# A change to a kernel

A Trainium2 kernel in raw Bass. Each change is traced through the code before it is run; then its result is given, and at the end why.

## The inputs

From the reference program:

~~~python
kernel_name = 'mk_decoder_preln_d2_seqx_r4_4f643d'
~~~

The reference program's inputs, by name, type and shape:

~~~text
x: float32 [4, 512, 256]
ctx_1024: float32 [4, 1601, 256]
L0_attn_norm_weight: float32 [256]
L0_attn_in_proj_w: float32 [1024, 256]
L0_attn_conv_w: float32 [512, 4]
L0_attn_conv_b: float32 [512]
L0_attn_x_proj_w: float32 [48, 512]
L0_attn_dt_proj_w: float32 [512, 16]
L0_attn_dt_proj_b: float32 [512]
L0_attn_A_log: float32 [512, 16]
L0_attn_D: float32 [512]
L0_attn_out_proj_w: float32 [256, 512]
L0_xattn_wq: float32 [256, 1024]
L0_xattn_wk: float32 [256, 1024]
L0_xattn_wv: float32 [256, 1024]
L0_xattn_wo: float32 [1024, 256]
L0_xattn_bo: float32 [256]
L0_xattn_w1: float32 [256, 1024]
L0_xattn_b1: float32 [1024]
L0_xattn_w2: float32 [1024, 256]
L0_xattn_b2: float32 [256]
L0_xattn_ln1_g: float32 [256]
L0_xattn_ln1_b: float32 [256]
L0_xattn_ln2_g: float32 [256]
L0_xattn_ln2_b: float32 [256]
L0_ffn_W_proj: float32 [256, 256]
L0_ffn_b_proj: float32 [256]
L0_ffn_W_gate: float32 [256, 8]
L0_ffn_W1: float32 [8, 256, 1024]
L0_ffn_b1: float32 [8, 1024]
L0_ffn_ln1_g: float32 [8, 1024]
L0_ffn_ln1_b: float32 [8, 1024]
L0_ffn_W2: float32 [8, 1024, 256]
L0_ffn_b2: float32 [8, 256]
L0_ffn_ln_g: float32 [256]
L0_ffn_ln_b: float32 [256]
L1_attn_in_proj_w: float32 [256, 1024]
L1_attn_conv_w: float32 [512, 1, 4]
L1_attn_conv_b: float32 [512]
L1_attn_x_proj_w: float32 [512, 33]
L1_attn_dt_w: float32 [512]
L1_attn_dt_b: float32 [512]
L1_attn_A_log: float32 [512, 16]
L1_attn_D: float32 [512]
L1_attn_out_proj_w: float32 [512, 256]
L1_xattn_Wq: float32 [256, 256]
L1_xattn_bq: float32 [256]
L1_xattn_Wk: float32 [256, 256]
L1_xattn_bk: float32 [256]
L1_xattn_Wv: float32 [256, 256]
L1_xattn_bv: float32 [256]
L1_xattn_Wo: float32 [256, 256]
L1_xattn_bo: float32 [256]
L1_ffn_Wfc_s: float32 [256, 1024]
L1_ffn_bfc_s: float32 [1024]
L1_ffn_Wproj_s: float32 [1024, 256]
L1_ffn_bproj_s: float32 [256]
L1_ffn_Wr: float32 [256, 8]
L1_ffn_Wfc: float32 [8, 256, 1024]
L1_ffn_bfc: float32 [8, 1024]
L1_ffn_Wproj: float32 [8, 1024, 256]
L1_ffn_bproj: float32 [8, 256]
~~~

## The kernel

This version passes the check below. Parts that the changes do not touch are left out, as marked.

~~~python
from contextlib import ExitStack
import numpy as np
import concourse.bass as bass
from concourse import mybir
STAGES = 3
F32 = mybir.dt.float32
U32 = mybir.dt.uint32
ALU = mybir.AluOpType
ACT = mybir.ActivationFunctionType
AX = mybir.AxisListType.X
B, T, D = 4, 512, 256
N = B * T
NT = N // 128
S = 1601
ST = 13
NH = 16
E = 8
HID = 1024
CAP = 512
TRASH = E * CAP
class Flow:
    def __init__(self, sem):
        self.names = ("pe", "act", "dve", "pool", "sp")
        self.q = {e: [] for e in self.names}
        self.new_sem = sem
        self.sem = {e: sem("s_" + e) for e in self.names}
        self.count = {}
        self.waited = {e: {} for e in self.names}
    def wait(self, eng, toks):
        for t in toks:
            if t is None:
                continue
            if isinstance(t, list):
                self.wait(eng, t)
                continue
            key, val = t
            if self.waited[eng].get(key, 0) < val:
                self.waited[eng][key] = val
                self.q[eng].append((None, self.sem[key], val))
    def put(self, eng, fn, toks, inc=True):
        self.wait(eng, toks)
        if not inc:
            self.q[eng].append((fn, None, 0))
            return None
        self.count[eng] = self.count.get(eng, 0) + 1
        self.q[eng].append((fn, self.sem[eng], 1))
        return (eng, self.count[eng])
    def dma(self, eng, key, fn, toks):
        if key not in self.sem:
            self.sem[key] = self.new_sem(key)
        self.wait(eng, toks)
        self.count[key] = self.count.get(key, 0) + 16
        self.q[eng].append((fn, self.sem[key], 16))
        return (key, self.count[key])
    def last(self, *engs):
        return [(e, self.count[e]) for e in engs if self.count.get(e)]
    def fence(self):
        now = self.last(*self.sem)
        for e in self.names:
            self.wait(e, [t for t in now if t[0] != e])
    def play(self, name, eng):
        for fn, sem, val in self.q[name]:
            if fn is None:
                eng.wait_ge(sem, val)
            elif sem is None:
                fn(eng)
            else:
                fn(eng).then_inc(sem, val)
class Ring:
    def __init__(self, aps):
        self.aps = list(aps)
        self.free = [[] for _ in self.aps]
        self.n = 0
    def take(self):
        i = self.n % len(self.aps)
        self.n += 1
        return i, self.aps[i], self.free[i]
    def done(self, i, *toks):
        self.free[i] = list(toks)
def build(nc, d, out):
    with ExitStack() as ctx:
        def sem(name):
            return ctx.enter_context(nc.semaphore(name))
        fl = Flow(sem)
        psum = ctx.enter_context(nc.psum_tensor("psum", [128, 8, 512], F32))
        uid = [0]
        def alloc(c, shape, dt=F32, name="t"):
            uid[0] += 1
            return c.enter_context(nc.sbuf_tensor(f"{name}{uid[0]}", shape, dt))
        def mm(o, lhsT, rhs, start, stop, *w, inc=False):
            return fl.put("pe", lambda e: e.matmul(o, lhsT, rhs, start=start, stop=stop), w, inc)
        def tr(o, i, *w, inc=False):
            n = i.shape[0]
            return fl.put("pe", lambda e: e.transpose(o, i, ident[0:n, 0:n]), w, inc)
        def act(o, i, f, *w, bias=0.0, scale=1.0, accum=None):
            return fl.put("act", lambda e: e.activation(o, i, f, bias=bias, scale=scale, accum_out=accum), w)
        def tt(eng, o, a, b, op, *w):
            return fl.put(eng, lambda e: e.tensor_tensor(o, a, b, op), w)
        def ts(eng, o, a, s1, s2, op0, op1, *w):
            if op1 is None:
                return fl.put(eng, lambda e: e.tensor_scalar(o, a, s1, None, op0), w)
            return fl.put(eng, lambda e: e.tensor_scalar(o, a, s1, s2, op0, op1), w)
        def stt(o, a, s, b, op0, op1, *w):
            return fl.put("dve", lambda e: e.scalar_tensor_tensor(out=o, in0=a, scalar=s, in1=b, op0=op0, op1=op1), w)
        def copy(eng, o, i, *w):
            if eng == "act":
                return fl.put(eng, lambda e: e.copy(o, i), w)
            return fl.put(eng, lambda e: e.tensor_copy(o, i), w)
        def red(o, i, op, *w, negate=False):
            return fl.put("dve", lambda e: e.tensor_reduce(o, i, AX, op, negate=negate), w)
        def rcp(o, i, *w):
            return fl.put("dve", lambda e: e.reciprocal(o, i), w)
        def fill(eng, o, v, *w):
            return fl.put(eng, lambda e: e.memset(o, v), w)
        def load(key, o, i, *w, eng="sp"):
            return fl.dma(eng, key, lambda e: e.dma_start(o, i), w)
        ident = alloc(ctx, [128, 128])[:, :]
        eps = alloc(ctx, [128, 1])[:, :]
        one = alloc(ctx, [128, 1])[:, :]
        c0 = fill("pool", ident, 0.0)
        c1 = fill("pool", eps, 1e-5)
        c1 = fill("pool", one, 1.0)
        c2 = fl.put("pool", lambda e: e.affine_select(out=ident, in_=ident, compare_op=ALU.not_equal, fill=1.0,
                                                      base=0, pattern=[[-1, 128]], channel_multiplier=1), [c0])
        for e in ("pe", "act", "dve"):
            fl.wait(e, [c2, c1])
        X = alloc(ctx, [128, NT, D])
        x_in = []
        for b in range(B):
            x_in.append(load(f"dx{b}", X[:, 4 * b:4 * b + 4, :], d["x"][b].rearrange("(t p) c -> p t c", p=128)))
        PVW = d["pv"].shape[1]
        PV = alloc(ctx, [128, PVW])
        pv_in = load("dpv", PV[:, :], d["pv"])
        for e in ("act", "dve", "pool"):
            fl.wait(e, [pv_in])
        def pv(name, n):
            o = d["pv_at"][name]
            return PV[:, o:o + n]
        def bc_load(c, name, n, key):
            o = d["bc_at"][name]
            t = alloc(c, [128, n], name="bc")
            tok = load(key, t[:, :], d["bc"][:, o:o + n].rearrange("a n -> (a n)").partition_broadcast(128))
            return t, tok
        x_ready = [[t] for t in x_in]
        def ln_stats(c, src, n, waits, wide=1, rows=None, name="st"):
            st = alloc(c, [128, n, 6 * wide], name=name)
            mv = alloc(c, [128, n, 2], name=name)
            sd = alloc(c, [128, n], name=name)
            rs = alloc(c, [128, n], name=name)
            return ln_stats_in(st, mv, sd, rs, src, n, waits, wide, rows)
        def ln_stats_in(st, mv, sd, rs, src, n, waits, wide=1, rows=None):
            toks = []
            pre = []
            if rows and min(rows) < 128:
                pre = [fill("dve", mv[:, :, :], 1.0, *waits)]
            for t in range(n):
                r = rows[t] if rows else 128
                a = src(t)
                w = a.shape[-1] // wide
                for k in range(wide):
                    s = fl.put("dve", lambda e, o=st[0:r, t, 6 * k:6 * k + 6], i=a[:, w * k:w * k + w]:
                               e.bn_stats(o, i), list(waits))
                toks.append((r, s))
            for t in range(n):
                r, s = toks[t]
                m = fl.put("dve", lambda e, o=mv[0:r, t, :], i=st[0:r, t, :]: e.bn_aggr(o, i), [s] + pre)
            q = act(sd[:, :], mv[:, :, 1], ACT.Sqrt, m, bias=eps)
            r = rcp(rs[:, :], sd[:, :], q)
            return mv, sd, rs, r
        def ln_apply(eng, o, i, mv, rs, t, *w, rows=128):
            return ts(eng, o, i, mv[0:rows, t, 0:1], rs[0:rows, t:t + 1], ALU.subtract, ALU.mult, *w)
        DR = {}
        def dram(name, shape):
            DR[name] = nc.dram_tensor(name, shape, F32, kind="Internal").ap()
            return DR[name]
        def mamba(L, R, rms):
            with ExitStack() as c:
                inw = alloc(c, [128, 2, 1024], name="inw")
                xpw = alloc(c, [128, 4, R + 32], name="xpw")
                dtw = alloc(c, [R, 512], name="dtw")
                outw = alloc(c, [128, 4, D], name="outw")
                w_in = load(L + "w", inw[:, :, :], d[L + "inw"])
                w_in = load(L + "w", xpw[:, :, :], d[L + "xpw"])
                w_in = load(L + "w", dtw[:, :], d[L + "dtw"])
                w_in = load(L + "w", outw[:, :, :], d[L + "outw"])
                scr = dram(L + "scr", [B, 32, T])
                xn_r = Ring([alloc(c, [128, D], name="xn")[:, :] for _ in range(4)])
                hT_r = Ring([alloc(c, [128, 2, T], name="hT") for _ in range(1)])
                xs_r = Ring([alloc(c, [128, 4, T + 3], name="xs") for _ in range(1)])
                sz_r = Ring([alloc(c, [128, 4, T], name="sz") for _ in range(2)])
                xc_r = Ring([alloc(c, [128, 4, T], name="xc") for _ in range(2)])
                dt_r = Ring([alloc(c, [128, 4, T], name="dt") for _ in range(2)])
                u_r = Ring([alloc(c, [128, 4, T], name="u") for _ in range(2)])
                tmp_r = Ring([alloc(c, [128, 4, T], name="tmp") for _ in range(1)])
                xd_r = Ring([alloc(c, [R + 32, T], name="xd") for _ in range(2)])
                bc_r = Ring([alloc(c, [128, 2, 4, T], name="bcr") for _ in range(2)])
                a_r = Ring([alloc(c, [128, T], name="a")[:, :] for _ in range(3)])
                bu_r = Ring([alloc(c, [128, T], name="bu")[:, :] for _ in range(4)])
                h_r = Ring([alloc(c, [128, T], name="h")[:, :] for _ in range(3)])
                hc_r = Ring([alloc(c, [128, T], name="hc")[:, :] for _ in range(3)])
                yt = alloc(c, [128, 4, T], name="yt")
                yt_free = []
                A = alloc(c, [128, 64], name="A")
                banks = Ring([psum[:, 4 + i, :] for i in range(4)])
                y_free = [[] for _ in range(4)]
# ... lines 206 to 301 left out
                def step(g):
                    return next(g, None)
# ... lines 304 to 306 left out
                def fetch(b, g):
                    i, bcs, fr = bc_r.take()
                    for j in range(2):
                        tk = load(L + f"bc{i}", bcs[:, j, :, :],
                                  scr[b, 16 * j + 4 * g:16 * j + 4 * g + 4, :].partition_broadcast(128),
                                  sts[b]["bc"], fr)
                    return i, bcs, tk
# ... lines 314 to 368 left out
        def to_features(src, o, banks, waits, ofree, pe_w=()):
            bk = [banks.take() for _ in range(2)]
            for t in range(4):
                for k in range(2):
                    p = tr(bk[k][1][:, 128 * t:128 * t + 128], src(t)[:, 128 * k:128 * k + 128],
                           waits(t), bk[k][2], inc=(t == 3 and k == 1))
            e0 = copy("act", o[:, 0, :], bk[0][1], p, ofree)
            banks.done(bk[0][0], e0)
            e1 = copy("dve", o[:, 1, :], bk[1][1], p, ofree)
            banks.done(bk[1][0], e1)
            return p, [e0, e1]
        def xattn0():
            with ExitStack() as c:
                wq = alloc(c, [128, 2, 1024], name="wq")
                w_q = load("x0wq", wq[:, :, :], d["x0wq"])
                g1, tg = bc_load(c, "x0ln1_g", D, "x0bc")
                b1, tg = bc_load(c, "x0ln1_b", D, "x0bc")
                g2, tg = bc_load(c, "x0ln2_g", D, "x0bc")
                b2, tg = bc_load(c, "x0ln2_b", D, "x0bc")
                bo, tg = bc_load(c, "x0bo", D, "x0bc")
                bb2, tg = bc_load(c, "x0b2", D, "x0bc")
                for e in ("pool", "dve"):
                    fl.wait(e, [tg])
                P = [alloc(c, [128, 8, D], name="P") for _ in range(B)]
# ... lines 393 to 433 left out
                    def ctx_load(b):
                        ib, cx, fc = cx_r.take()
                        tk = load(f"cx{ib}", cx[:, 0:12, :], ctx_d[b, 0:1536, :].rearrange("(t p) c -> p t c", p=128), fc)
                        tk = load(f"cx{ib}", cx[0:rows[12], 12, :], ctx_d[b, 1536:S, :], fc)
                        return ib, cx, tk
# ... lines 439 to 468 left out
                        def g_tile(t, kk):
                            q = rows[t]
                            jk, kn, tkn = kk
                            for f in range(2):
                                for h in range(2):
                                    p = mm(psum[:, 2 * f + h, :], cx[0:q, t, 128 * f:128 * f + 128],
                                           kn[0:q, 512 * h:512 * h + 512], t == 0, t == ST - 1, tkn,
                                           g_free if t == 0 else None, inc=(f == 1 and h == 1))
                            kn_r.done(jk, p)
                            return p
# ... lines 479 to 506 left out
                Q = alloc(c, [128, NT, D], name="Q")
# ... lines 508 to 608 left out
        def ffn0():
            with ExitStack() as c:
# ... lines 611 to 620 left out
                w_p = load("m0w", wg[:, :, :], d["m0wg"])
                bp, tb_ = bc_load(c, "m0bp", D, "m0bc")
                lg_, tb_ = bc_load(c, "m0ln_g", D, "m0bc")
                lb_, tb_ = bc_load(c, "m0ln_b", D, "m0bc")
                for e in ("pool", "dve"):
                    fl.wait(e, [tb_])
                banks = Ring([psum[:, i, :] for i in range(4)])
                mvx, sdx, rsx, r = ln_stats(c, lambda t: X[:, t, :], NT, [q for b in range(B) for q in x_ready[b]])
                XF = alloc(c, [128, NT, D], name="XF")
# ... lines 630 to 727 left out
                def weights(e):
                    i, W1, f1 = W1r.take()
                    j, W2, f2 = W2r.take()
                    k, b1, f3 = b1r.take()
                    l, b2, f4 = b2r.take()
                    tk = load(f"m0e{i}", W1[:, :, :], d["m0W1"][e], f1)
                    tk = load(f"m0e{i}", W2[:, :, :], d["m0W2"][e], f2)
                    o = d["bc_at"]["m0b1"] + HID * e
                    tk = load(f"m0e{i}", b1[:, :], d["bc"][:, o:o + HID].rearrange("a n -> (a n)").partition_broadcast(128), f3)
                    o = d["bc_at"]["m0b2"] + D * e
                    tk = load(f"m0e{i}", b2[:, :], d["bc"][:, o:o + D].rearrange("a n -> (a n)").partition_broadcast(128), f4)
                    return i, W1, W2, b1, b2, tk
                def rows_in(e):
                    i, xe, f = xe_r.take()
                    tk = load(f"m0x{i}", xe[:, :, :], buf[CAP * e:CAP * e + CAP, :].rearrange("(t p) c -> p t c", p=128), f, sc)
                    return i, xe, tk
# ... lines 744 to 747 left out
                    ixe, xe, xtk = nx
                    if e + 1 < E:
                        nw = weights(e + 1)
                        nx = rows_in(e + 1)
                    it, xT, fx = xT_r.take()
                    p, ev = to_features(lambda t: xe[:, t, :], xT, banks, lambda t: xtk, fx)
                    xe_r.done(ixe, p)
                    ihn, hN, fn = hN_r.take()
                    hb = []
                    for t in range(4):
                        i, ps, fr = h_r.take()
                        for h in range(2):
                            for k in range(2):
                                p = mm(ps[:, h, :], xT[:, k, 128 * t:128 * t + 128], W1[:, k, 512 * h:512 * h + 512],
                                       k == 0, k == 1, ev, wtk, fr, inc=(h == 1 and k == 1))
                        v = tt("dve", hN[:, t, :].rearrange("p (a n) -> p a n", a=2), ps,
                               b1[:, :].rearrange("p (a n) -> p a n", a=2), ALU.add, p, fn, wtk)
                        h_r.done(i, v)
                        hb.append(v)
                    xT_r.done(it, p)
                    mv, sd, rs, r = ln_stats_in(*stb, lambda t: hN[:, t, :], 4, hb, 2)
                    nn = [ln_apply("dve", hN[:, t, :], hN[:, t, :], mv, rs, t, r) for t in range(4)]
                    iht, hT, fh = hT_r.take()
                    gs = []
                    for o in range(8):
                        i, bank, fr = banks.take()
                        for t in range(4):
                            p = tr(bank[:, 128 * t:128 * t + 128], hN[:, t, 128 * o:128 * o + 128], nn, fr, inc=(t == 3))
                        g0 = act(hT[:, o, :], bank, ACT.Gelu, p, fh, bias=pv("m0ln1_b", 64)[:, 8 * e + o:8 * e + o + 1],
                                 scale=pv("m0ln1_g", 64)[:, 8 * e + o:8 * e + o + 1])
                        banks.done(i, g0)
                        gs.append(g0)
                    hN_r.done(ihn, p)
                    io, ob, fo = ob_r.take()
                    oo = []
                    for t in range(4):
                        i, bank, fr = banks.take()
                        for o in range(8):
                            p = mm(bank[:, 0:D], hT[:, o, 128 * t:128 * t + 128], W2[:, o, :], o == 0, o == 7, gs[o], fr,
                                   inc=(o == 7))
                        v = tt("dve", ob[:, t, :], bank[:, 0:D], b2[:, :], ALU.add, p, fo)
                        banks.done(i, v)
                        oo.append(v)
                    hT_r.done(iht, p)
                    W1r.done(iw, p)
                    W2r.done(iw, p)
                    b1r.done(iw, v)
                    b2r.done(iw, v)
                    od = load(f"m0o{io}", res[CAP * e:CAP * e + CAP, :].rearrange("(t p) c -> p t c", p=128), ob[:, :, :], oo)
                    ob_r.done(io, od)
                R = alloc(c, [128, NT, D], name="R")
                done = fl.last("m0o0", "m0o1")
                gw = []
                for t in range(NT):
                    gt = fl.dma("pool", f"m0g{t}", lambda e, t=t: e.indirect_dma_start(
                        R[:, t, :], None, res, bass.IndirectOffsetOnAxis(ap=get_i[:, t:t + 1], axis=0)), [q6, zd, done])
                    gw.append(ts("dve", R[:, t, :], R[:, t, :], ws[:, t:t + 1], None, ALU.mult, None, gt, wt))
                mv, sd, rs, r = ln_stats(c, lambda t: R[:, t, :], NT, gw)
                for t in range(NT):
                    v = ln_apply("dve", R[:, t, :], R[:, t, :], mv, rs, t, r)
                    v = tt("pool", R[:, t, :], R[:, t, :], lg_[:, :], ALU.mult, v)
                    v = tt("pool", R[:, t, :], R[:, t, :], lb_[:, :], ALU.add, v)
                    v = tt("pool", X[:, t, :], X[:, t, :], R[:, t, :], ALU.add, v)
                    x_ready[t // 4] = [v]
            fl.fence()
        def xattn1():
            with ExitStack() as c:
                wq = alloc(c, [128, 2, 512], name="wq")
                wk = alloc(c, [128, 2, 512], name="wk")
                wv = alloc(c, [128, 2, D], name="wv")
                wo = alloc(c, [128, 2, D], name="wo")
                for n, t in (("x1wq", wq), ("x1wk", wk), ("x1wv", wv), ("x1wo", wo)):
                    w_in = load("x1w", t[:, :, :], d[n])
                bv, tb_ = bc_load(c, "x1bv", D, "x1bc")
                bo, tb_ = bc_load(c, "x1bo", D, "x1bc")
                for e in ("pool", "dve"):
                    fl.wait(e, [tb_])
                mask = alloc(c, [128, 128], name="mask")
                z = fill("pool", mask[:, :], 0.0)
                mk = fl.put("pool", lambda e: e.affine_select(out=mask[:, :], in_=mask[:, :], compare_op=ALU.is_ge,
                            fill=-1e30, base=0, pattern=[[-1, 128]], channel_multiplier=1), [z])
                banks = Ring([psum[:, i, :] for i in (4, 5)])
                obank = Ring([psum[:, i, :] for i in (6, 7)])
                mv, sd, rs, r = ln_stats(c, lambda t: X[:, t, :], NT, [q for b in range(B) for q in x_ready[b]])
                fn_r = Ring([alloc(c, [128, 4, D], name="fn") for _ in range(1)])
                fT_r = Ring([alloc(c, [128, 2, T], name="fT") for _ in range(1)])
                cT_r = Ring([alloc(c, [128, 2, T], name="cT") for _ in range(2)])
                q_r = Ring([alloc(c, [128, 4, T], name="q") for _ in range(2)])
                k_r = Ring([alloc(c, [128, 4, T], name="k") for _ in range(2)])
                v_r = Ring([alloc(c, [128, 4, D], name="v") for _ in range(2)])
                p_r = Ring([alloc(c, [128, 4, T], name="p") for _ in range(2)])
                pT_r = Ring([alloc(c, [128, T], name="pT")[:, :] for _ in range(4)])
                nm_r = Ring([alloc(c, [128, 4], name="nm")[:, :] for _ in range(4)])
                sm_r = Ring([alloc(c, [128, NH], name="sm")[:, :] for _ in range(2)])
                o_r = Ring([alloc(c, [128, D], name="o")[:, :] for _ in range(2)])
                oT_r = Ring([alloc(c, [128, 2, 128], name="oT") for _ in range(2)])
                s_free = []
                for b in range(B):
                    ic, cT, fc = cT_r.take()
                    ct = load(f"x1c{ic}", cT[:, :, :], d["x1ctxT"][b], fc)
                    i_f, fn, ff = fn_r.take()
                    w = [ln_apply("dve", fn[:, t, :], X[:, 4 * b + t, :], mv, rs, 4 * b + t, r, ff) for t in range(4)]
                    it, fT, ft = fT_r.take()
                    p, ev = to_features(lambda t: fn[:, t, :], fT, banks, lambda t: w[t], ft)
                    fn_r.done(i_f, p)
                    iq, q, fq = q_r.take()
                    ik, k_, fk = k_r.take()
                    iv, v_, fv = v_r.take()
                    qk = []
                    for g in range(4):
                        for dst, src, wgt, bias, eng, fd in ((q, fT, wq, "x1bq", "act", fq), (k_, cT, wk, "x1bk", "dve", fk)):
                            i, bank, fr = banks.take()
                            for k in range(2):
                                p = mm(bank, wgt[:, k, 128 * g:128 * g + 128], src[:, k, :], k == 0, k == 1,
                                       ev, ct, w_in, fr, inc=(k == 1))
                            if eng == "act":
                                e0 = act(dst[:, g, :], bank, ACT.Identity, p, fd, bias=pv(bias, 4)[:, g:g + 1])
                            else:
                                e0 = ts("dve", dst[:, g, :], bank, pv(bias, 4)[:, g:g + 1], None, ALU.add, None, p, fd)
                            banks.done(i, e0)
                            qk.append(e0)
                    fT_r.done(it, p)
                    vv = []
                    for t in range(4):
                        i, bank, fr = banks.take()
                        for k in range(2):
                            p = mm(bank[:, 0:D], cT[:, k, 128 * t:128 * t + 128], wv[:, k, :], k == 0, k == 1, ct, w_in, fr,
                                   inc=(k == 1))
                        e0 = tt("dve", v_[:, t, :], bank[:, 0:D], bv[:, :], ALU.add, p, fv)
                        banks.done(i, e0)
                        vv.append(e0)
                    cT_r.done(ic, p)
                    for qt in range(4):
                        W = 128 * (qt + 1)
                        ism, sm, fsm = sm_r.take()
                        iob, obk, fob = obank.take()
                        for g in range(4):
                            for i in range(4):
                                ps = psum[:, i, 0:W]
                                lo = 32 * i
                                mm(ps, q[lo:lo + 16, g, 128 * qt:128 * qt + 128], k_[lo:lo + 16, g, 0:W], True, False,
                                   qk, s_free)
                            for i in range(4):
                                p = mm(psum[:, i, W - 128:W], ident, mask[:, :], False, True, mk, inc=True)
                            inm, nm, fnm = nm_r.take()
                            m0 = red(nm, psum[:, 0:4, 0:W], ALU.max, p, fnm)
                            m1 = ts("dve", nm, nm, -0.25, None, ALU.mult, None, m0)
                            ip, pp, fp = p_r.take()
                            for i in range(4):
                                h = 4 * g + i
                                ex = act(pp[:, i, 0:W], psum[:, i, 0:W], ACT.Exp, m1, fp, fsm, bias=nm[:, i:i + 1],
                                         scale=0.25, accum=sm[:, h:h + 1])
                            s_free = [ex]
                            nm_r.done(inm, ex)
                            for i in range(4):
                                h = 4 * g + i
                                ib, bank, fr = banks.take()
                                for kt in range(qt + 1):
                                    p = tr(bank[:, 128 * kt:128 * kt + 128], pp[:, i, 128 * kt:128 * kt + 128], ex, fr,
                                           inc=(kt == qt))
                                ipt, pT, fpt = pT_r.take()
                                e0 = copy("dve" if i % 2 else "act", pT[:, 0:W], bank[:, 0:W], p, fpt)
                                banks.done(ib, e0)
                                for kt in range(qt + 1):
                                    po = mm(obk[:, 16 * h:16 * h + 16], pT[:, 128 * kt:128 * kt + 128],
                                            v_[:, kt, 16 * h:16 * h + 16], kt == 0, kt == qt, e0, vv, fob, inc=(kt == qt))
                                pT_r.done(ipt, po)
                            p_r.done(ip, p)
                        rr = rcp(sm, sm, ex)
                        io, o, fo = o_r.take()
                        on = tt("dve", o.rearrange("p (h j) -> p h j", h=NH), obk[:, 0:D].rearrange("p (h j) -> p h j", h=NH),
                                sm.unsqueeze(2).to_broadcast([128, NH, 16]), ALU.mult, rr, po, fo)
                        sm_r.done(ism, on)
                        obank.done(iob, on)
                        i, bank, fr = banks.take()
                        for k in range(2):
                            p = tr(bank[:, 128 * k:128 * k + 128], o[:, 128 * k:128 * k + 128], on, fr, inc=(k == 1))
                        io2, oT, fo2 = oT_r.take()
                        e0 = copy("act", oT[:, :, :], bank[:, 0:256].rearrange("p (k n) -> p k n", k=2), p, fo2)
                        banks.done(i, e0)
                        o_r.done(io, p)
                        i, bank, fr = banks.take()
                        for k in range(2):
                            p = mm(bank[:, 0:D], oT[:, k, :], wo[:, k, :], k == 0, k == 1, e0, fr, inc=(k == 1))
                        oT_r.done(io2, p)
                        t = 4 * b + qt
                        xa = tt("dve", X[:, t, :], X[:, t, :], bank[:, 0:D], ALU.add, p)
                        banks.done(i, xa)
                        xb = tt("pool", X[:, t, :], X[:, t, :], bo[:, :], ALU.add, xa)
                    q_r.done(iq, po)
                    k_r.done(ik, po)
                    v_r.done(iv, po)
                    x_ready[b] = [xb]
            fl.fence()
        def ffn1():
            with ExitStack() as c:
                wr = alloc(c, [128, 2, E], name="wr")
                bpr = alloc(c, [E, D], name="bpr")
                w_r = load("m1r", wr[:, :, :], d["m1wr"])
                w_r = load("m1r", bpr[:, :], d["m1bproj"])
                bs, tb_ = bc_load(c, "m1bps", D, "m1r")
                fl.wait("pool", [tb_])
                W1r = Ring([alloc(c, [128, 2, HID], name="W1") for _ in range(2)])
                W2r = Ring([alloc(c, [128, 8, D], name="W2") for _ in range(2)])
                def weights(e):
                    i, W1, f1 = W1r.take()
                    j, W2, f2 = W2r.take()
                    tk = load(f"m1e{i}", W1[:, :, :], d["m1W1"][e], f1)
                    tk = load(f"m1e{i}", W2[:, :, :], d["m1W2"][e], f2)
                    return i, W1, W2, tk
                nw = weights(0)
                banks = Ring([psum[:, i, :] for i in range(4)])
                mv, sd, rs, r = ln_stats(c, lambda t: X[:, t, :], NT, [q for b in range(B) for q in x_ready[b]])
                fT = alloc(c, [128, 2, N], name="fT")
                lg = alloc(c, [128, NT, E], name="lg")
                fn_r = Ring([alloc(c, [128, 4, D], name="fn") for _ in range(2)])
                fw, lgw = [], []
                for b in range(B):
                    i_f, fn, ff = fn_r.take()
                    w = [ln_apply("dve", fn[:, t, :], X[:, 4 * b + t, :], mv, rs, 4 * b + t, r, ff) for t in range(4)]
                    p, ev = to_features(lambda t: fn[:, t, :], fT[:, :, T * b:T * b + T], banks, lambda t: w[t], [])
                    fn_r.done(i_f, p)
                    fw.append(ev)
                    i, bank, fr = banks.take()
                    for t in range(4):
                        for k in range(2):
                            p = mm(bank[:, E * t:E * t + E], fT[:, k, T * b + 128 * t:T * b + 128 * t + 128], wr[:, k, :],
                                   k == 0, k == 1, ev, w_r, fr, inc=(k == 1))
                    v = copy("dve", lg[:, 4 * b:4 * b + 4, :], bank[:, 0:4 * E].rearrange("p (t e) -> p t e", e=E), p)
                    banks.done(i, v)
                    lgw.append(v)
                m1 = alloc(c, [128, NT], name="m1")
                m2 = alloc(c, [128, NT], name="m2")
                o1 = alloc(c, [128, NT, E], name="o1")
                o2 = alloc(c, [128, NT, E], name="o2")
                pr = alloc(c, [128, NT, E], name="pr")
                l2 = alloc(c, [128, NT, E], name="l2")
                ss = alloc(c, [128, NT], name="ss")
                gate = alloc(c, [128, NT, E], name="gate")
                gT = alloc(c, [E, N], name="gT")
                _, v = first_max(c, lg[:, :, :], lgw, m1, o1)
                u = tt("dve", pr[:, :, :], lg[:, :, :], m1[:, :].unsqueeze(2).to_broadcast([128, NT, E]), ALU.subtract, v)
                u = act(pr[:, :, :], pr[:, :, :], ACT.Exp, u)
                s = red(ss[:, :], pr[:, :, :], ALU.add, u)
                s = rcp(ss[:, :], ss[:, :], s)
                u = tt("dve", pr[:, :, :], pr[:, :, :], ss[:, :].unsqueeze(2).to_broadcast([128, NT, E]), ALU.mult, s)
                v = stt(l2[:, :, :], o1[:, :, :], -3e38, lg[:, :, :], ALU.mult, ALU.add, v)
                _, v = first_max(c, l2[:, :, :], v, m2, o2)
                v = tt("dve", o1[:, :, :], o1[:, :, :], o2[:, :, :], ALU.add, v)
                v = tt("dve", gate[:, :, :], pr[:, :, :], o1[:, :, :], ALU.mult, v, u)
                s = red(ss[:, :], gate[:, :, :], ALU.add, v)
                s = rcp(ss[:, :], ss[:, :], s)
                gt = tt("dve", gate[:, :, :], gate[:, :, :], ss[:, :].unsqueeze(2).to_broadcast([128, NT, E]), ALU.mult, s)
                acc = [None] * NT
                for b in range(B):
                    i, bank, fr = banks.take()
                    for t in range(4):
                        p = tr(bank[0:E, 128 * t:128 * t + 128], gate[:, 4 * b + t, :], gt, fr, inc=(t == 3))
                    e0 = copy("act", gT[:, T * b:T * b + T], bank[0:E, :], p)
                    banks.done(i, e0)
                    for t in range(4):
                        n = 4 * b + t
                        i, bank, fr = banks.take()
                        p = mm(bank[:, 0:D], gT[:, 128 * n:128 * n + 128], bpr[:, :], True, True, e0, w_r, fr, inc=True)
                        v = tt("pool", X[:, n, :], X[:, n, :], bs[:, :], ALU.add, mv_done(r), fl.last("dve"))
                        acc[n] = tt("dve", X[:, n, :], X[:, n, :], bank[:, 0:D], ALU.add, p, v)
                        banks.done(i, acc[n])
                hT_r = Ring([alloc(c, [128, 8, T], name="hT") for _ in range(2)])
                hb = Ring([psum[:, 4 + i, :] for i in range(4)])
                for e in range(E + 1):
                    iw, W1, W2, wtk = nw
                    if e < E:
                        nw = weights(e + 1)
                    for b in range(B):
                        ih, hT, fh = hT_r.take()
                        gs = []
                        for o in range(8):
                            i, bank, fr = hb.take()
                            for k in range(2):
                                p = mm(bank, W1[:, k, 128 * o:128 * o + 128], fT[:, k, T * b:T * b + T], k == 0, k == 1,
                                       fw[b], wtk, fr, inc=(k == 1))
                            g0 = act(hT[:, o, :], bank, ACT.Gelu_apprx_tanh, p, fh,
                                     bias=pv("m1b", 72)[:, 8 * e + o:8 * e + o + 1])
                            hb.done(i, g0)
                            gs.append(g0)
                        for t in range(4):
                            n = 4 * b + t
                            i, bank, fr = banks.take()
                            for o in range(8):
                                p = mm(bank[:, 0:D], hT[:, o, 128 * t:128 * t + 128], W2[:, o, :], o == 0, o == 7, gs[o], fr,
                                       inc=(o == 7))
                            if e < E:
                                acc[n] = stt(X[:, n, :], bank[:, 0:D], gate[:, n, e:e + 1], X[:, n, :], ALU.mult, ALU.add,
                                             p, acc[n], gt)
                            else:
                                acc[n] = tt("dve", X[:, n, :], X[:, n, :], bank[:, 0:D], ALU.add, p, acc[n])
                            banks.done(i, acc[n])
                        hT_r.done(ih, p)
                        if e == E:
                            x_ready[b] = [acc[4 * b + 3]]
                    W1r.done(iw, p)
                    W2r.done(iw, p)
            fl.fence()
        def mv_done(r):
            return r
        stages = [lambda: mamba("A", 16, True), xattn0, ffn0, lambda: mamba("B", 1, False), xattn1, ffn1]
        for s in stages[:STAGES]:
            s()
        for b in range(B):
            o = load("dout", out[b].rearrange("(t p) c -> p t c", p=128), X[:, 4 * b:4 * b + 4, :], x_ready[b])
        fl.wait("sp", [o])
        block = ctx.enter_context(nc.Block())
        @block.sync
        def _(eng):
            fl.play("sp", eng)
        @block.gpsimd
        def _(eng):
            fl.play("pool", eng)
        @block.scalar
        def _(eng):
            fl.play("act", eng)
        @block.vector
        def _(eng):
            fl.play("dve", eng)
        @block.tensor
        def _(eng):
            fl.play("pe", eng)
def _rows(w):
    k, f = w.shape
    return np.ascontiguousarray(w.reshape(k // 128, 128, f).transpose(1, 0, 2))
def _cols(v):
    return v.reshape(-1, 128).T
def layout(i):
    a = {}
    a["x"] = i["x"]
    a["ctx"] = i["ctx_1024"]
    pvs, bcs = [], []
    a["Ainw"] = _rows(i["L0_attn_in_proj_w"].T)
    a["Axpw"] = _rows(i["L0_attn_x_proj_w"].T)
    a["Adtw"] = i["L0_attn_dt_proj_w"].T
    a["Aoutw"] = _rows(i["L0_attn_out_proj_w"].T)
    a["Binw"] = _rows(i["L1_attn_in_proj_w"])
    xp = i["L1_attn_x_proj_w"]
    a["Bxpw"] = _rows(np.concatenate([xp[:, 32:33], xp[:, 0:32]], axis=1))
    a["Bdtw"] = i["L1_attn_dt_w"].reshape(1, 512)
    a["Boutw"] = _rows(i["L1_attn_out_proj_w"])
    for L, s, conv, dtb in (("A", "L0_attn_", i["L0_attn_conv_w"], "dt_proj_b"),
                            ("B", "L1_attn_", i["L1_attn_conv_w"].reshape(512, 4), "dt_b")):
        pvs.append((L + "A_log", i[s + "A_log"].reshape(4, 128, 16).transpose(1, 0, 2).reshape(128, 64)))
        pvs.append((L + "cw", conv.reshape(4, 128, 4).transpose(1, 0, 2).reshape(128, 16)))
        pvs.append((L + "cb", _cols(i[s + "conv_b"])))
        pvs.append((L + "dtb", _cols(i[s + dtb])))
        pvs.append((L + "D", _cols(i[s + "D"])))
    pvs.append(("Anw", _cols(i["L0_attn_norm_weight"])))
    for n in ("wq", "wk", "wv", "wo", "w1", "w2"):
        a["x0" + n] = _rows(i["L0_xattn_" + n])
    pvs.append(("x0b1", _cols(i["L0_xattn_b1"])))
    for n in ("ln1_g", "ln1_b", "ln2_g", "ln2_b", "bo", "b2"):
        bcs.append(("x0" + n, i["L0_xattn_" + n]))
    a["m0wp"] = _rows(i["L0_ffn_W_proj"])
    a["m0wg"] = _rows(i["L0_ffn_W_gate"])
    a["m0W1"] = np.stack([_rows(w) for w in i["L0_ffn_W1"]])
    a["m0W2"] = np.stack([_rows(w) for w in i["L0_ffn_W2"]])
    pvs.append(("m0ln1_g", _cols(i["L0_ffn_ln1_g"].reshape(-1))))
    pvs.append(("m0ln1_b", _cols(i["L0_ffn_ln1_b"].reshape(-1))))
    bcs += [("m0bp", i["L0_ffn_b_proj"]), ("m0ln_g", i["L0_ffn_ln_g"]), ("m0ln_b", i["L0_ffn_ln_b"]),
            ("m0b1", i["L0_ffn_b1"].reshape(-1)), ("m0b2", i["L0_ffn_b2"].reshape(-1))]
    def slots(w):
        r = np.zeros((w.shape[0], 16, 32), w.dtype)
        r[:, :, 0:16] = w.reshape(w.shape[0], 16, 16)
        return r.reshape(w.shape[0], 512)
    a["x1wq"] = _rows(slots(i["L1_xattn_Wq"].T))
    a["x1wk"] = _rows(slots(i["L1_xattn_Wk"].T))
    a["x1wv"] = _rows(i["L1_xattn_Wv"].T)
    a["x1wo"] = _rows(i["L1_xattn_Wo"].T)
    a["x1ctxT"] = np.stack([_rows(t[0:512].T) for t in i["ctx_1024"]])
    pvs.append(("x1bq", _cols(slots(i["L1_xattn_bq"].reshape(1, 256))[0])))
    pvs.append(("x1bk", _cols(slots(i["L1_xattn_bk"].reshape(1, 256))[0])))
    bcs += [("x1bv", i["L1_xattn_bv"]), ("x1bo", i["L1_xattn_bo"])]
    a["m1wr"] = _rows(i["L1_ffn_Wr"])
    a["m1bproj"] = i["L1_ffn_bproj"]
    a["m1W1"] = np.stack([_rows(w) for w in i["L1_ffn_Wfc"]] + [_rows(i["L1_ffn_Wfc_s"])])
    a["m1W2"] = np.stack([_rows(w) for w in i["L1_ffn_Wproj"]] + [_rows(i["L1_ffn_Wproj_s"])])
    pvs.append(("m1b", _cols(np.concatenate([i["L1_ffn_bfc"].reshape(-1), i["L1_ffn_bfc_s"]]))))
    bcs.append(("m1bps", i["L1_ffn_bproj_s"]))
    at, n = {}, 0
    for k, v in pvs:
        at[k] = n
        n += v.shape[1]
    a["pv"] = np.concatenate([v for _, v in pvs], axis=1)
    bat, n = {}, 0
    for k, v in bcs:
        bat[k] = n
        n += v.shape[0]
    a["bc"] = np.concatenate([v for _, v in bcs]).reshape(1, -1)
    return {k: np.ascontiguousarray(v) for k, v in a.items()}, at, bat
def kernel(**inputs):
    import concourse.bacc as _bacc
    from concourse.bass_utils import run_bass_kernel_spmd as _run
    arrays, at, bat = layout({k: np.asarray(v) for k, v in inputs.items()})
    nc = _bacc.Bacc("TRN2", target_bir_lowering=False, num_devices=1)
    d = {k: nc.dram_tensor("in_" + k, v.shape, mybir.dt.from_np(v.dtype), kind="ExternalInput").ap()
         for k, v in arrays.items()}
    d["pv_at"], d["bc_at"] = at, bat
    out = nc.dram_tensor("out_0", (B, T, D), F32, kind="ExternalOutput").ap()
    build(nc, d, out)
    r = _run(nc, [{"in_" + k: v for k, v in arrays.items()}], core_ids=[0])
    return r.results[0]["out_0"]
~~~

## The check

Each version is built for the chip and then run in the instruction-level simulator with its race detector on. The run must end, and the outputs must be finite and agree with the reference within bounds. A version can fail by a data race, a semaphore race, a deadlock, NaN or inf, wrong values, a read of memory that it has not written, or a refusal by the build. The simulator fills memory that was never written with NaN and refuses most reads of bytes that still belong to an earlier tile.

## Change 1, to the kernel above

~~~diff
--- before.py
+++ after.py
@@ -2,7 +2,7 @@
 import numpy as np
 import concourse.bass as bass
 from concourse import mybir
-STAGES = 3
+STAGES = 6
 F32 = mybir.dt.float32
 U32 = mybir.dt.uint32
 ALU = mybir.AluOpType
@@ -945,7 +945,7 @@
                 bpr = alloc(c, [E, D], name="bpr")
                 w_r = load("m1r", wr[:, :, :], d["m1wr"])
                 w_r = load("m1r", bpr[:, :], d["m1bproj"])
-                bs, tb_ = bc_load(c, "m1bps", D, "m1r")
+                bs, tb_ = bc_load(c, "m1bps", D, "m1bc")
                 fl.wait("pool", [tb_])
                 W1r = Ring([alloc(c, [128, 2, HID], name="W1") for _ in range(2)])
                 W2r = Ring([alloc(c, [128, 8, D], name="W2") for _ in range(2)])
~~~

### Trace

1. The diff by hunk.
   - Hunk 1: `STAGES` 3 → 6, so `mamba("B", 1, False)`, `xattn1` and `ffn1` are now emitted. They touch all eight PSUM banks, new SBUF tiles, DRAM `Bscr`, and keys `B*`, `x1*`, `m1*`.
   - Hunk 2: the `bs` broadcast load moves from key `m1r` to `m1bc`. The pool wait follows it through `tb_`.

2. Hunk 2. Key `m1r` now receives `wr` (16) and `bpr` (32), so `w_r` = ("m1r", 32). Can another DMA help fill 32? The Trainium skill's "DMA: Bandwidth & Descriptors" says engines post their +1s independently, so a third load on that key could. None remains, and 32 is the full total. `tb_` = ("m1bc", 16) covers one load. `bs` is read only by pool, after `fl.wait("pool", [tb_])`.

3. Other shared keys. `x1w` has four loads and is waited at 64; `x1bc` has two, waited at 32. `x1c0` serves b=0 and b=2, and the b=2 load waits `fc`, the PE token following PE's own wait at 16. `m1e0` gets 32 at e=0 and 64 at e=2; the e=2 loads wait the e=0 matmul token. `dout` is waited only at 64.

4. Mamba B. R=1 gives `xpw` 33 columns, matching the concatenated 1+32, and `dtw` [1,512]. Its tiles are no larger than A's. Most of the body is left out, so nothing is claimed about it. `fetch` issues two loads per key from `Bscr` after `sts[b]["bc"]` and `fr`. `fl.fence()` at the ends of ffn0 and xattn1 covers slot reuse there.

5. xattn1 projections, b=0. `fn` waits `r`; `fT` is filled by ACT and DVE, and PE waits `ev`, `ct`, `w_in`. Banks 4 and 5 alternate, each released by its evacuation. The q and k slots are 32 wide with 16 used; the biases are [128,4] from the same `slots`.

6. Scores. At qt=0, W=128; at qt=3, W=512, exactly one bank. Four K=16 matmuls start at partitions 0, 32, 64, 96. Do different row tiles share a bank? They write `psum[:, i, ...]`, banks 0 to 3, one each. The mask matmul with start False finds bits set by the same bank's score matmul, so it adds on the last 128 columns. Earlier columns keep their scores. `red` waits the last mask token; the skill page "TensorE: Matmul & The Clock Gate" says matmuls complete in program order. The next g overwrites banks 0–3 only after `s_free = [ex]`, which itself follows `m1`.

7. Does one head's start destroy another in `obk`? Head h writes columns 16h to 16h+15, its kt loop closes before head h+1 starts, and a start clears bits, not data, per the skill's "PSUM — Partial Sum Buffer". Finished columns survive. `on` waits `po` and `rr`; banks 6 and 7 return through `fob`. The slot of `sm` is reused only after `on`, that of `pp` after the last transpose, `pT` after `po`, `o` after its transposes.

8. Mask values: `is_ge` keeps p − k ≥ 0, so the diagonal stays and every row has a finite maximum. The exponent of about −1e30 gives 0, with no inf. X tile t is updated by DVE, then by pool waiting `xa`; statistics for later batches came from untouched tiles.

9. ffn1 routing. `lg` collects four 8-column groups per bank, closed one at a time. `first_max` is left out; its uses get `lgw` and `v`. `stt` uses −3e38·o1 + lg, finite for a 0/1 mask. `gate` waits both `v` and `u`. Is the pool's X += bs ordered against DVE's LN reads? It waits `fl.last("dve")`, later than every `ln_apply`; the DVE add then waits `v` and `p`.

10. Expert loop. At e=0 slot 1 is loaded free; at e=1 slot 0 is reloaded after e=0's `p`; at e=8 no prefetch occurs, and index 8 exists in the nine-entry stacks. `m1b` has 72 columns, last index 71. `hb` uses banks 4–7, `banks` 0–3, so ACT and DVE evacuations are disjoint. `hT` waits `fh`. `acc[n]` chains each X update.

11. Deadlock: each token names an instruction already enqueued, so no cycle forms. Space: xattn1 holds roughly 120 KiB with X, and ffn1 about the same, far below 208 KiB.

12. The forecast is a pass. The riskiest new access is the wait on `w_r`, which the separate `"m1bc"` key closes; next is the score-plus-mask accumulation, closed by `s_free` and one bank per row tile. The remaining doubt is the unseen `rms=False` path.

Verdict before the run: it passes the check (chance of passing: 82 in 100).

### Result

The version passed the check.

## Why change 1 passed

A near version failed with a semaphore race:

~~~text
SemaphoreRace: PE (I-18989) waits for semaphore $161 m1r >= 32, which can be met by SP (I-419) (incremented it to 16), SP (I-420) (incremented it to 32) and also by SP (I-420) (incremented it to 32), SP (I-421) (incremented it to 48): on hardware the wait may pass after either.
~~~

From that version to this one:

~~~diff
--- before.py
+++ after.py
@@ -946,5 +946,5 @@
                 w_r = load("m1r", wr[:, :, :], d["m1wr"])
                 w_r = load("m1r", bpr[:, :], d["m1bproj"])
-                bs, tb_ = bc_load(c, "m1bps", D, "m1r")
+                bs, tb_ = bc_load(c, "m1bps", D, "m1bc")
                 fl.wait("pool", [tb_])
                 W1r = Ring([alloc(c, [128, 2, HID], name="W1") for _ in range(2)])
~~~

The place most easily broken is PE's wait on `w_r` before the router matmul `p = mm(bank[:, E * t:E * t + E], ...)`. `w_r` is the token ("m1r", 32), the sum of the loads of `wr` and `bpr`. With `bs, tb_ = bc_load(c, "m1bps", D, "m1bc")` no other DMA increments `m1r`, so 32 is its full total and both loads have landed. Pool waits `tb_` = ("m1bc", 16), one load on its own semaphore.

The near version put `bs` on `m1r` as a third load. Its message says that PE's wait for `m1r >= 32` can be met by I-419 and I-420, and also by I-420 and I-421, the increment to 48. I-421 is likely the `bs` load: the message names only SP, but that load is the third on the key and nothing on SP waits between the three.

The deciding rule comes from the message. The Trainium skill's "DMA: Bandwidth & Descriptors" backs it: a DMA's engines finish independently, so a partial total on a semaphore shared by DMAs in flight together does not say which DMA landed.

With `STAGES = 3` `ffn1` was never emitted; `STAGES = 6` emits it. The other multi-load keys there, such as `m1e0`, are waited at the full total, and reloads follow the matmuls' `p`.

The trace in hindsight. The forecast was right. Step 2 decided it: it asked whether a third load could help fill 32, and counted two loads, 16 then 32, on `m1r`. Steps 3, 6, 7 and 10 close other shared keys and PSUM banks with counts that hold on recount: `x1w` 64, `x1bc` 32, `m1b` last index 71.

Step 4 rested on the left-out body of `mamba`, and step 9 on the left-out `first_max`. The pass settles both doubts for the simulator, including the `rms=False` path named in step 12; it settles nothing about the chip.

To carry over. When a stage is enabled or a load is moved between semaphore keys, count every DMA on each key and check that each increment that a wait does not count is ordered after the wait or after the increments that it counts.
